# A change to a kernel

A Trainium2 kernel in raw Bass. Each change is traced through the code before it is run; then its result is given, and at the end why.

## The reference

~~~python
import numpy as np
import jax
import jax.numpy as jnp
def _softmax(x, axis=-1):
    return jax.nn.softmax(x, axis=axis)
def _gelu(x):
    return jax.nn.gelu(x, approximate=True)
def _silu(x):
    return jax.nn.silu(x)
def _sigmoid(x):
    return jax.nn.sigmoid(x)
def _layernorm(x, axis=-1, eps=1e-05):
    m = jnp.mean(x, axis=axis, keepdims=True)
    v = jnp.var(x, axis=axis, keepdims=True)
    return (x - m) / jnp.sqrt(v + eps)
def _scatter_add(tgt, idx, src, axis=0):
    return tgt.at[idx].add(src)
def _segment_sum(src, seg, n):
    return jax.ops.segment_sum(src, seg, n)
kernel_name = 'mk_sandwich_d1_jaxref_r8_1efdc5'
def setup_inputs(seed: int=0):
    np.random.seed(seed)
    _w = jnp.asarray
    def _L0_attn_setup():
        import jax, jax.numpy as jnp
        import numpy as np
        K_DIM = 64
        SQRT_K = float(np.sqrt(K_DIM))
        def build_metric(halves, diagonals_nk):
            H, K = diagonals_nk.shape
            iu, ju = np.triu_indices(K, k=1)
            m = jnp.zeros((H, K, K), dtype=halves.dtype).at[:, iu, ju].set(halves)
            m = m + m.transpose(0, 2, 1)
            d = np.arange(K)
            return m.at[:, d, d].set(diagonals_nk)
        key = jax.random.key(seed)
        ks = jax.random.split(key, 6)
        B, W, C, H = (2, 256, 128, 16)
        K = C // H
        return {'in_sequence_bwc': jax.random.normal(ks[0], (B, W, C), dtype=jnp.float32), 'projection_1nck': jax.random.normal(ks[1], (1, H, C, K), dtype=jnp.float32), 'halves': jax.random.normal(ks[2], (H, K * (K + 1) // 2 - K), dtype=jnp.float32), 'diagonals_nk': jax.random.normal(ks[3], (H, K), dtype=jnp.float32), 'mixer_w': jax.random.normal(ks[4], (C, C), dtype=jnp.float32), 'mixer_b': jax.random.normal(ks[5], (C,), dtype=jnp.float32)}
    _L0_attn_in = _L0_attn_setup()
    def _L0_ffn_setup():
        import jax, jax.numpy as jnp
        import numpy as np
        E = 8
        H = 128
        M = 256
        K = 2
        SE = 1
        BSZ, SEQ = (2, 128)
        W_SCALE = 0.02
        key = jax.random.key(seed)
        ks = jax.random.split(key, 9)
        return {'x': jax.random.normal(ks[0], (BSZ, SEQ, H), jnp.float32), 'gate_w': jax.random.normal(ks[1], (E, H), jnp.float32) * W_SCALE, 'beta': jnp.zeros((E,), jnp.float32), 'gate_proj_w': jax.random.normal(ks[2], (E, H, M), jnp.float32) * W_SCALE, 'up_proj_w': jax.random.normal(ks[3], (E, H, M), jnp.float32) * W_SCALE, 'down_proj_w': jax.random.normal(ks[4], (E, M, H), jnp.float32) * W_SCALE, 'shared_gate_w': jax.random.normal(ks[5], (SE, H, M), jnp.float32) * W_SCALE, 'shared_up_w': jax.random.normal(ks[6], (SE, H, M), jnp.float32) * W_SCALE, 'shared_down_w': jax.random.normal(ks[7], (SE, M, H), jnp.float32) * W_SCALE}
    _L0_ffn_in = _L0_ffn_setup()
    _d = {'L0_attn_in_sequence_bwc': _L0_attn_in['in_sequence_bwc'], 'L0_attn_projection_1nck': _L0_attn_in['projection_1nck'], 'L0_attn_halves': _L0_attn_in['halves'], 'L0_attn_diagonals_nk': _L0_attn_in['diagonals_nk'], 'L0_attn_mixer_w': _L0_attn_in['mixer_w'], 'L0_attn_mixer_b': _L0_attn_in['mixer_b'], 'L0_ffn_gate_w': _L0_ffn_in['gate_w'], 'L0_ffn_beta': _L0_ffn_in['beta'], 'L0_ffn_gate_proj_w': _L0_ffn_in['gate_proj_w'], 'L0_ffn_up_proj_w': _L0_ffn_in['up_proj_w'], 'L0_ffn_down_proj_w': _L0_ffn_in['down_proj_w'], 'L0_ffn_shared_gate_w': _L0_ffn_in['shared_gate_w'], 'L0_ffn_shared_up_w': _L0_ffn_in['shared_up_w'], 'L0_ffn_shared_down_w': _L0_ffn_in['shared_down_w']}
    _x0 = _d['L0_attn_in_sequence_bwc']
    _d['L0_attn_in_sequence_bwc'] = jax.random.normal(jax.random.fold_in(jax.random.key(seed), 1), (2, 2048, 128), dtype=_x0.dtype)
    del _x0
    return _d
def reference(L0_attn_in_sequence_bwc, L0_attn_projection_1nck, L0_attn_halves, L0_attn_diagonals_nk, L0_attn_mixer_w, L0_attn_mixer_b, L0_ffn_gate_w, L0_ffn_beta, L0_ffn_gate_proj_w, L0_ffn_up_proj_w, L0_ffn_down_proj_w, L0_ffn_shared_gate_w, L0_ffn_shared_up_w, L0_ffn_shared_down_w):
    def _L0_attn_ref(in_sequence_bwc, projection_1nck, halves, diagonals_nk, mixer_w, mixer_b):
        import jax, jax.numpy as jnp
        import numpy as np
        K_DIM = 64
        SQRT_K = float(np.sqrt(K_DIM))
        def build_metric(halves, diagonals_nk):
            H, K = diagonals_nk.shape
            iu, ju = np.triu_indices(K, k=1)
            m = jnp.zeros((H, K, K), dtype=halves.dtype).at[:, iu, ju].set(halves)
            m = m + m.transpose(0, 2, 1)
            d = np.arange(K)
            return m.at[:, d, d].set(diagonals_nk)
        B, W, C = in_sequence_bwc.shape
        metric_nkk = build_metric(halves, diagonals_nk)
        proj_nck = projection_1nck[0]
        proj_bnwk = jnp.einsum('bwc,nck->bnwk', in_sequence_bwc, proj_nck)
        pm_bnwk = jnp.einsum('bnwk,nkl->bnwl', proj_bnwk, metric_nkk)
        dots_bnww = jnp.einsum('bnwl,bnvl->bnwv', pm_bnwk, proj_bnwk)
        nudged_bnwk = jnp.einsum('bnwv,bnvk->bnwk', dots_bnww, proj_bnwk)
        nudged_bwc = nudged_bnwk.transpose(0, 2, 1, 3).reshape(B, W, C)
        return nudged_bwc @ mixer_w.T + mixer_b
    def _L0_ffn_ref(x, gate_w, beta, gate_proj_w, up_proj_w, down_proj_w, shared_gate_w, shared_up_w, shared_down_w):
        import jax, jax.numpy as jnp
        import numpy as np
        E = 8
        H = 128
        M = 256
        K = 2
        SE = 1
        BSZ, SEQ = (2, 128)
        W_SCALE = 0.02
        B0, S0, H0 = x.shape
        xt = x.reshape(-1, H0)
        B = xt.shape[0]
        logits = xt @ gate_w.T
        _, idx = jax.lax.top_k(logits + beta, K)
        probs = jax.nn.sigmoid(jnp.take_along_axis(logits, idx, axis=-1))
        c = jnp.zeros((B, E), xt.dtype).at[jnp.arange(B)[:, None], idx].add(probs)
        g = jnp.einsum('bh,ehm->bem', xt, gate_proj_w)
        u = jnp.einsum('bh,ehm->bem', xt, up_proj_w)
        h = jax.nn.silu(g) * u
        eo = jnp.einsum('bem,emh->beh', h, down_proj_w)
        combined = jnp.einsum('beh,be->bh', eo, c)
        sg = jnp.einsum('bh,ehm->bem', xt, shared_gate_w)
        su = jnp.einsum('bh,ehm->bem', xt, shared_up_w)
        sh = jax.nn.silu(sg) * su
        shared_out = jnp.einsum('bem,emh->beh', sh, shared_down_w).sum(axis=1)
        return (combined + shared_out).reshape(B0, S0, H0)
    x = L0_attn_in_sequence_bwc
    x = x + _layernorm(_L0_attn_ref(_layernorm(x, axis=-1), L0_attn_projection_1nck, L0_attn_halves, L0_attn_diagonals_nk, L0_attn_mixer_w, L0_attn_mixer_b), axis=-1)
    x = x + _layernorm(_L0_ffn_ref(_layernorm(x, axis=-1), L0_ffn_gate_w, L0_ffn_beta, L0_ffn_gate_proj_w, L0_ffn_up_proj_w, L0_ffn_down_proj_w, L0_ffn_shared_gate_w, L0_ffn_shared_up_w, L0_ffn_shared_down_w), axis=-1)
    return x
_drawn_inputs = setup_inputs
def setup_inputs(seed=0):
    import zlib
    import numpy as np
    out = dict(_drawn_inputs(seed))
    spreads = {'L0_ffn_beta': (0.0, 0.1)}
    factors = {}
    for name, (base, spread) in spreads.items():
        noise = np.random.default_rng([zlib.crc32(name.encode()), seed]).standard_normal(out[name].shape)
        drawn = base * np.exp(spread * noise) if base else spread * noise
        out[name] = jnp.asarray(drawn.astype(out[name].dtype))
    for name, factor in factors.items():
        out[name] = (out[name] * factor).astype(out[name].dtype)
    return out
~~~

## The kernel

This version passes the check below. Parts that the changes do not touch are left out, as marked.

~~~python
from contextlib import ExitStack
import concourse.bass as bass
from concourse import mybir
F32 = mybir.dt.float32
F32R = mybir.dt.float32r
# ... lines 6 to 11 stand in the diff
P = 128
G = 4
EPS = 1e-5
TOPK = 2
def build_sandwich(nc, x, proj, halves, diag, mixer_w, mixer_b, gate_w, beta,
                   wg, wu, wd, sg, su, sd, out):
    B, W, C = x.shape
    H, K = diag.shape
    E, _, M = wg.shape
    MC = M // P
    TPB = W // P
    QS = TPB // G
    STEPS = B * QS
    TILES = B * TPB
    T = B * W
    assert C == P and H * K == P and B == 2 and TOPK * M == 4 * P and STEPS == E
    REGION = T + P
    XN, W0, W1, DEST, ID, PS = 0, P, P + 1, P + 2, P + 3, P + 4
    SENT_ROW = P + 4
    ROW = 2 * P + 4
    ALL_ROWS = E * REGION
    UNROLL = 12
    FIRST = (T + (E - 1) * (P - 1)) // P
    SECOND = FIRST
    SLOTS = FIRST + SECOND
    EARLY = 5
    LATE = FIRST - UNROLL
    assert (EARLY * G * P - E * (P - 1)) // P >= UNROLL
    NOWHERE = ALL_ROWS + P
    SENT = 16 * G
    RING = 24
    GROUPS = -(-SLOTS // UNROLL)
    x_v = x.rearrange("b (p j) c -> p b j c", p=P)
    out_v = out.rearrange("b (p j) c -> p b j c", p=P)
    with ExitStack() as ctx:
        def sb(name, shape, dt=F32):
            return ctx.enter_context(nc.sbuf_tensor(name, shape, dt))
        def sem(name):
            return ctx.enter_context(nc.semaphore(name))
        low_d = nc.dram_tensor("lower_rows", [ALL_ROWS + P, SENT_ROW], F32).ap()
        high_d = nc.dram_tensor("higher_rows", [ALL_ROWS + P, ROW], F32).ap()
        res_d = nc.dram_tensor("token_results", [T, C], F32).ap()
        res_v = res_d.rearrange("(p t) c -> p t c", p=P)
        X = sb("X", [P, B, TPB, C])
        xnT = sb("xnT", [P, B, TPB * P])
        x1 = sb("x1", [P, B, TPB, C])
# ... lines 58 to 61 left out
        down = sb("down", [P, E + 1, MC, C])
        down_nmean = sb("down_nmean", [P, E + 1, MC])
        warm = sb("warm", [P, G * P], BF16)
        ident = sb("ident", [P, P])
# ... lines 66 to 73 left out
        bias_hi = sb("bias_hi", [2, C], F32R)
        bias_2 = sb("bias_2", [2, C], F32R)
# ... lines 76 to 80 left out
        empty_row = sb("empty_row", [P, ROW])
# ... lines 82 to 87 left out
        mix = sb("mix", [P, C])
        mixT = sb("mixT", [P, C])
# ... lines 90 to 97 left out
        gw = sb("gw", [E, C])
# ... lines 99 to 115 left out
        mv3 = [sb(f"mv3_{u}", [P, G, 2]) for u in range(2)]
        src = [sb(f"src{u}", [P, G, SENT_ROW]) for u in range(STEPS)]
        slot = [sb(f"slot{u}", [P, G], U32) for u in range(STEPS)]
        xT = [sb(f"xT{u}", [P, G * P]) for u in range(2)]
        silT = [sb(f"silT{a}", [P, G * P]) for a in range(MC)]
        xn_all = sb("xn_all", [P, 4, G, C])
        xn = [xn_all[:, u] for u in range(4)]
# ... lines 123 to 127 left out
        ix = sb("ix", [P, G, 8], U32)
# ... lines 129 to 143 left out
        step_of = [sb(f"step_of{n}", [1, E]) for n in range(4)]
        upto_e = sb("upto_e", [1, E + 1])
# ... lines 146 to 153 stand in the diff
        row_f = sb("row_f", [1, LATE])
        row_g = sb("row_g", [1, LATE])
        row_i = sb("row_i", [1, SLOTS], I32)
# ... lines 157 to 159 left out
        need_f = sb("need_f", [1, SECOND])
        need_i = sb("need_i", [1, SECOND], I32)
# ... lines 162 to 169 stand in the diff
        hid = [work[:, 2 + v // 2, v % 2, :] for v in range(6)]
        down_junk = work[:, 0, 0, :].rearrange("p (a c) -> p a c", a=MC)
        junk = [work[:, 1 + u].rearrange("p v (i c) -> p (v i) c", c=C) for u in range(2)]
        first_y = X
        bank = [ctx.enter_context(nc.psum_tensor(f"bank{i}", [P, 512], F32)) for i in range(8)]
# ... lines 175 to 185 left out
        xT_ps = ysh_ps = bank[2]
# ... lines 187 to 190 left out
        slot_ps = [bank[n] for n in (1, 3, 4, 5, 6, 7, 0, 2)]
# ... lines 192 to 226 left out
        x1_done = sem("x1_done")
# ... lines 228 to 230 left out
        xt_done = sem("xt_done")
        xT_tr = sem("xT_tr")
# ... lines 233 to 238 left out
        prob_c = sem("prob_c")
# ... lines 240 to 245 stand in the diff
        hid_done = sem("hid_done")
# ... lines 247 to 249 left out
        empty_out = sem("empty_out")
        pads_out = sem("pads_out")
        high_pads = sem("high_pads")
# ... lines 253 to 258 left out
        early_tables = sem("early_tables")
# ... lines 260 to 266 stand in the diff
        slot_mm = sem("slot_mm")
# ... lines 268 to 273 left out
        store_out = [sem(f"store_out{v}") for v in range(RING)]
# ... lines 275 to 286 left out
        def after(eng, s, value):
            if not isinstance(value, int) or value > 0:
                eng.wait_ge(s, value)
        def ring(r):
            return r % RING
        def uses(v):
            return len(range(v, SLOTS, RING))
        def group(j):
            return slice(j * UNROLL, min((j + 1) * UNROLL, SLOTS))
        def length(j):
            return min(UNROLL, SLOTS - j * UNROLL)
        def wait_tables(eng, j):
# ... lines 299 to 302 left out
            if (j + 1) * UNROLL > FIRST:
# ... lines 304 to 306 left out
        def tile(t, s, i):
            return t[:, s // QS, s % QS * G + i, :]
# ... lines 309 to 311 left out
        def _(sp):
# ... lines 313 to 325 left out
            sp.dma_start(gu_f[:, 0:E, M:2 * M], wu.rearrange("e h m -> h e m")).then_inc(gu_in, 16)
            for e in range(E):
                sp.dma_start(down[:, e, :, :], wd[e].rearrange("(a p) h -> p a h", p=P)).then_inc(down_in, 16)
            sp.wait_ge(route_consts, 1)
            sp.dma_start(low_d[ALL_ROWS:ALL_ROWS + P, :], empty_row[:, 0:SENT_ROW]).then_inc(empty_out, 16)
# ... lines 331 to 342 stand in the diff
            for r in range(UNROLL):
                load(r)
            pad_at = [sp.alloc_register(f"pad_at{e}") for e in range(TOPK * E)]
            sp.wait_ge(pad_ready, 1)
            sp.reg_load(pad_at, pad_row[0:1, 0:TOPK * E])
            for e in range(E - 1):
                row = sp.snap(pad_at[e], min_val=0, max_val=ALL_ROWS)
                sp.dma_start(low_d[bass.ds(row, P), :], empty_row[:, 0:SENT_ROW]).then_inc(pads_out, 16)
            sp.wait_ge(row_table, 1)
            sp.wait_ge(rows_out[1], SENT * (STEPS - EARLY))
            sp.wait_ge(empty_out, 32)
            sp.wait_ge(pads_out, 16 * (E - 1))
            for r in range(UNROLL, SLOTS):
                if r % UNROLL == 0:
                    if (r // UNROLL + 1) * UNROLL > FIRST:
                        sp.wait_ge(second_tables, 1)
                    sp.reg_load(first_row[0:length(r // UNROLL)], row_i[0:1, group(r // UNROLL)])
                if r == FIRST:
                    sp.wait_ge(high_pads, 16 * (E - 1))
                if r >= FIRST:
                    b = r - FIRST
                    sp.wait_ge(first_landed, sp.value_load(need_i[0:1, b:b + 1], min_val=UNROLL, max_val=FIRST))
                load(r)
                if RING <= r < RING + E - 1:
                    e = E + 1 + r - RING
                    row = sp.snap(pad_at[e], min_val=0, max_val=ALL_ROWS)
                    sp.dma_start(high_d[bass.ds(row, P), :], empty_row[:]).then_inc(high_pads, 16)
            for v in range(RING):
                sp.wait_ge(store_out[v], 16 * uses(v))
            for s in range(STEPS):
                sp.dma_start(tiles(first_y, s)[:, 0:G // 2], res_v[:, s * G:s * G + G // 2, :]).then_inc(y_in[s], 16)
# ... lines 374 to 378 left out
        def _(gp):
            done = [0]
            def link(ins):
                done[0] += 1
                ins.then_inc(pool_chain, 1)
                gp.wait_ge(pool_chain, done[0])
            nc.gpsimd.memset(mhalf[:], -0.5)
            nc.gpsimd.memset(ucomp[:], 0.0).then_inc(zeroed, 1)
            link(nc.gpsimd.memset(ident[:], 0.0))
            link(nc.gpsimd.affine_select(out=ident[:], in_=ident[:], compare_op=ALU.not_equal, fill=1.0,
                                         base=0, pattern=[[-1, P]], channel_multiplier=1))
            nc.gpsimd.memset(ones_row[:], 1.0)
            nc.gpsimd.tensor_scalar(lower[:], ident[0:2, 0:1], 1.0, None, ALU.subtract)
            nc.gpsimd.tensor_scalar(centre[:], ident[:], 1.0 / P, None, ALU.subtract).then_inc(consts, 1)
# ... lines 393 to 410 left out
            for i in range(STEPS):
                nc.gpsimd.iota(src[i][:, :, ID:ID + 1].rearrange("p i a -> p (i a)").bitcast(I32), pattern=[[1, G]],
                               base=i * G, channel_multiplier=TILES).then_inc(ids_done, 1)
            def ln1(s):
                gp.wait_ge(mv1_done, s + 1)
                nc.gpsimd.tensor_scalar(nmean1[:, s, :], mv1[:, s, :, 0], -1.0, None, ALU.mult)
                gp.wait_ge(vpe1_done, s + 1)
# ... lines 418 to 422 left out
            gp.wait_ge(metric_in, 16 * K)
            nc.gpsimd.tensor_tensor(ubig[:].rearrange("p (h k) -> p h k", h=H),
                                    bc(ucomp[:], 1, [P, H, K]), headmask[:], ALU.mult).then_inc(metric_ready, 1)
            link(nc.gpsimd.tensor_scalar(iddiag[:], ident[:], dcomp[:], None, ALU.mult))
            gp.wait_ge(metric_ready, 1)
# ... lines 428 to 437 left out
            link(nc.gpsimd.memset(empty_row[:], 0.0))
            nc.gpsimd.memset(empty_row[:, DEST:ID + 1].bitcast(I32), NOWHERE).then_inc(route_consts, 1)
            ln1(QS + 1)
            def powers(i, lo=0, hi=2):
                u = i % 2
                if lo == 0:
                    gp.wait_ge(vpe3_done, i + 1)
                    after(gp, xt_done, (i - 1) * G)
                if hi == 2:
                    gp.wait_ge(vpe2_done, i + 2)
                    after(gp, x1_done, i * G)
# ... lines 449 to 451 left out
                else:
# ... lines 453 to 458 stand in the diff
                        src[i][:, n, :], None).then_inc(rows_out[i >= EARLY], 16)
            powers(-1, lo=1)
            ln1(QS + 2)
            powers(0, hi=1)
            powers(0, lo=1)
# ... lines 464 to 468 left out
            def landed(r):
                gp.wait_ge(store_out[ring(r)], 16 * (r // RING + 1))
                gp.sem_inc(first_landed, 1)
            for r in range(FIRST):
                gp.wait_ge(first_done, r + 1)
                nc.gpsimd.indirect_dma_start(
                    high_d, bass.IndirectOffsetOnAxis(ap=rowt[ring(r)][:, DEST:DEST + 1].bitcast(U32), axis=0),
                    rowt[ring(r)][:, :], None, bounds_check=ALL_ROWS - 1, oob_is_err=False
                ).then_inc(store_out[ring(r)], 16)
                if r >= 3:
                    landed(r - 3)
            for r in range(FIRST - 3, FIRST):
                landed(r)
            for r in range(FIRST, SLOTS):
                gp.wait_ge(sum2_done, r - FIRST + 1)
                nc.gpsimd.indirect_dma_start(
                    res_d, bass.IndirectOffsetOnAxis(ap=rowt[ring(r)][:, ID:ID + 1].bitcast(U32), axis=0),
                    rowt[ring(r)][:, PS:PS + P], None, bounds_check=T - 1, oob_is_err=False
                ).then_inc(store_out[ring(r)], 16)
            for n, (s, at, count) in enumerate(units[:ROOT]):
                u = n % 2
                after(gp, sum_done, n - 1)
                gp.wait_ge(sumsq4_done, n + 1)
                nc.gpsimd.tensor_scalar(vpe[u][:, 1, 0:count], sumsq[u][:, 0:count], 1.0 / P, EPS, ALU.mult,
                                        ALU.add).then_inc(ln4_c, 1)
                gp.wait_ge(ln4_c, 2 * n + 1)
# ... lines 495 to 497 left out
        def _(act):
# ... lines 499 to 507 left out
            def normalise(s, first, last):
                if first == 0:
                    act.wait_ge(ln1_done, s + 1)
                    after(act, gram_tr, s - 3)
                for i in range(first, last):
                    nc.scalar.activation(xn[s % 4][:, i, :], tile(X, s, i), ACT.Identity, bias=shift1[:, s, i:i + 1],
                                         scale=rstd1[:, s, i:i + 1]).then_inc(xn_done, 1)
            def weight_copy(n, dst, of):
                act.wait_ge(prep_mm, n)
                nc.scalar.activation(dst[:], of, ACT.Copy).then_inc(prep_sb, 1)
            def gram_copy(b):
                act.wait_ge(gram_done, b + 1)
                nc.scalar.activation(S_sb[b][:], S_ps[b], ACT.Copy).then_inc(chain_sb[b], 1)
            def chain_copy(b, n, dst):
                act.wait_ge(chain_mm[b], n)
                nc.scalar.activation(dst[b][:], chain_ps[b], ACT.Copy).then_inc(chain_sb[b], 1)
            def LT_copy():
                act.wait_ge(LT_mm, 1)
                nc.scalar.activation(LT[:], LT_ps, ACT.Copy).then_inc(LT_sb, 1)
            def squares(i):
                act.wait_ge(attn_mm, i + 1)
                after(act, vpe2_done, i - 1)
                for n in range(G):
                    last = nc.scalar.activation(junk[i % 2][:, n, :], attn_ps[i][:, n * P:(n + 1) * P], ACT.Square,
                                                accum_out=sumsq[i % 2][:, n:n + 1])
                last.then_inc(sumsq_done, 1)
            def xT_copy(i):
                act.wait_ge(xT_tr, i + 1)
                after(act, gu_mm, (i - 1) * MC)
                nc.scalar.activation(xT[i % 2][:], xT_ps[:, :], ACT.Copy).then_inc(xT_sb, 1)
            def tanh(i):
                act.wait_ge(lgb_done, i + 1)
                after(act, prob_c, (i - 1) * 2)
                nc.scalar.activation(th[i % 2][:], lg_ps, ACT.Tanh, scale=0.5).then_inc(th_done, 1)
            def silu(i, a):
                act.wait_ge(gu_mm, i * MC + a + 1)
                after(act, hid_done, (i - 1) * MC + a + 1)
                nc.scalar.activation(silT[a][:], gate_ps[a][:, :], ACT.Silu).then_inc(silu_done, 1)
            def ysh_copy(i):
                act.wait_ge(ysh_mm, i + 1)
                nc.scalar.activation(yshT[:, i, :], ysh_ps[:, :], ACT.Copy).then_inc(ysh_done, 1)
            def centre_down(e, n):
                for a in range(MC):
                    last = nc.scalar.activation(down_junk[:, a, :], down[:, e, a, :], ACT.Copy, scale=-1.0 / C,
                                                accum_out=down_nmean[:, e, a:a + 1])
                last.then_inc(down_c, 1)
                act.wait_ge(down_c, 2 * n + 1)
                for a in range(MC):
# ... lines 556 to 565 stand in the diff
                act.reg_load(gate_of[0:length(j)], exp_i[0:1, group(j)])
            def weight_copy_of(r):
                at = 0
                e = act.snap(gate_of[r % UNROLL], min_val=0, max_val=E - 1)
                nc.scalar.activation(wcur[r % COPIES][:, at:at + M],
                                     gu_f[:, bass.ds(e, 1), at:at + M].rearrange("p a m -> p (a m)"),
                                     ACT.Copy).then_inc(act_cur, 1)
            act.wait_ge(consts, 1)
            nc.scalar.activation(ones_r[:], ones_row[:], ACT.Copy)
# ... lines 575 to 585 left out
            squares(0)
            squares(1)
# ... lines 588 to 593 stand in the diff
            act.wait_ge(shared_in, 48)
            centre_down(E, 0)
            gram_copy(1)
            act.wait_ge(down_in, 16 * E)
# ... lines 598 to 603 stand in the diff
                    chain_copy(1, 3, R_sb)
                    chain_copy(1, 4, A_sb)
# ... lines 606 to 609 left out
                    for a in range(MC):
                        silu(i - 2, a)
# ... lines 612 to 617 stand in the diff
                    weight_copy_of(0)
                tanh(i)
# ... lines 620 to 627 left out
            row_copy(0)
            weight_copy_of(3)
            silu(STEPS - 1, 1)
            row_copy(1)
            def routed(r):
                if r < SLOTS:
# ... lines 634 to 641 stand in the diff
                    weight_copy_of(r + AHEAD)
            ysh_copy(DIRECT - 1)
            row_copy(2)
            for r in range(SLOTS):
                routed(r)
            for v in range(RING):
# ... lines 648 to 652 left out
            for n, (s, at, count) in enumerate(units):
                u = n % 2
                act.wait_ge(z_mm, n + 1)
                after(act, ln4_c, min(n - 1, ROOT) * 2)
                if n >= ROOT + 2:
                    act.wait_ge(newton_c, (n - 1 - ROOT) * 4)
                for i in range(count):
                    last = nc.scalar.activation(junk[u][:, i, :], z_ps[n][:, i * P:(i + 1) * P], ACT.Square,
                                                accum_out=sumsq[u][:, i:i + 1])
                last.then_inc(sumsq4_done, 1)
# ... lines 663 to 667 left out
        def _(dve):
            def stats1(s):
# ... lines 670 to 672 left out
                for i in range(G):
                    dve.wait_ge(st1_w, s * G + i + 1)
                    last = nc.vector.bn_aggr(mv1[:, s, i, :], st1[s % 2][:, i, :])
                last.then_inc(mv1_done, 1)
# ... lines 677 to 717 left out
            def residual(i):
                second_power(i)
                for n in range(G):
                    nc.vector.scalar_tensor_tensor(
                        out=tile(x1, i, n), in0=attn_ps[i][:, n * P:(n + 1) * P],
                        scalar=rstd[(i - 1) % 2][:, 1, n:n + 1], in1=tile(X, i, n), op0=ALU.mult, op1=ALU.add
                    ).then_inc(x1_done, 1)
                for n in range(G):
                    dve.wait_ge(x1_done, i * G + n + 1)
                    nc.vector.bn_stats(st3[i % 2][:, n, :], tile(x1, i, n)).then_inc(st3_w, 1)
                for n in range(G):
                    dve.wait_ge(st3_w, i * G + n + 1)
                    last = nc.vector.bn_aggr(mv3[i % 2][:, n, :], st3[i % 2][:, n, :])
                last.then_inc(mv3_done, 1)
                dve.wait_ge(mv3_done, i + 1)
                after(dve, rstd3_done, i - 1)
# ... lines 734 to 741 stand in the diff
                def link(ins, n):
                    ins.then_inc(choose_c, 1)
# ... lines 744 to 747 left out
                for n in range(G):
                    last = nc.vector.max(mx[:, n, :], lgb[:, n, :])
                link(last, 1)
                for n in range(G):
                    last = nc.vector.max_index(ix[:, n, :], mx[:, n, :], lgb[:, n, :])
                link(last, 2)
# ... lines 754 to 757 left out
                after(dve, prefix_mm, i)
# ... lines 759 to 764 left out
            def places(i):
                dve.wait_ge(prefix_mm, i + 1)
                nc.vector.tensor_tensor(place[:], pre_ps[:, 0:G, :], bc(carry[:], 1, [P, G, TOPK * E]),
                                        ALU.add).then_inc(place_c, 1)
                dve.wait_ge(prob_c, i * 2 + 2)
                nc.vector.tensor_scalar(src[i][:, :, W0:W1 + 1], weight[:], 0.5, 0.5, ALU.mult, ALU.add)
                dve.wait_ge(place_c, i * 3 + 1)
                nc.vector.tensor_tensor(picked[:].rearrange("p i k e -> p i (k e)"),
                                        chosen[:].rearrange("p i k e -> p i (k e)"), place[:], ALU.mult).then_inc(place_c, 1)
                dve.wait_ge(place_c, i * 3 + 2)
                with nc.allow_low_precision(reason="whole numbers below 2 ** 24"):
                    nc.vector.tensor_reduce(slot[i][:], picked[:, :, 0, :], axis=AX.X, op=ALU.add)
                    nc.vector.tensor_reduce(src[i][:, :, DEST:DEST + 1].rearrange("p i a -> p (i a)").bitcast(U32),
                                            picked[:, :, 1, :], axis=AX.X, op=ALU.add).then_inc(src_done, 1)
                nc.vector.tensor_tensor(carry[:], carry[:], pre_ps[:, G, :], ALU.add).then_inc(place_c, 1)
                dve.wait_ge(place_c, i * 3 + 3)
# ... lines 781 to 822 left out
            def table_part(n):
# ... lines 824 to 838 left out
                elif n == 5:
                    nc.vector.tensor_tensor(past, bc(iota_r[:, 0:LATE], 2, [1, LATE, E]), bc(ends[1][:], 1, [1, LATE, E]),
                                            ALU.is_ge).then_inc(tab_c, 1)
                elif n == 6:
                    nc.vector.tensor_tensor(past_s, past, bc(step_of[2][:], 1, [1, LATE, E]),
                                            ALU.mult).then_inc(tab_c, 1)
                elif n == 7:
                    nc.vector.tensor_reduce(row_f[:], past_s, axis=AX.X, op=ALU.add).then_inc(tab_c, 1)
                elif n == 8:
                    nc.vector.scalar_tensor_tensor(out=row_g[:], in0=row_f[:], scalar=taken[:, 0:1], in1=iota_r[:, 0:LATE],
                                                   op0=ALU.add, op1=ALU.add).then_inc(tab_c, 1)
                elif n == 9:
                    nc.vector.tensor_scalar(row_i[:, UNROLL:FIRST], row_g[:], float(E * REGION), None,
                                            ALU.min).then_inc(row_table, 1)
                elif n == 10:
                    nc.vector.tensor_reduce(exp_f[:], past, axis=AX.X, op=ALU.add).then_inc(tab_c, 1)
# ... lines 855 to 897 left out
            def up_copy(r):
                e = dve.snap(up_of[r % UNROLL], min_val=0, max_val=E - 1)
                nc.vector.tensor_copy(wcur[r % COPIES][:, M:2 * M],
                                      gu_f[:, bass.ds(e, 1), M:2 * M].rearrange("p a m -> p (a m)")).then_inc(dve_cur, 1)
# ... lines 902 to 948 left out
            def first_sum(r):
                row = rowt[ring(r)]
                nc.vector.tensor_scalar(row[:, PS:PS + P], slot_ps[r % 8][:, 0:C], row[:, W0:W0 + 1], None,
                                        ALU.mult).then_inc(first_done, 1)
            def second_sum(r):
                row = rowt[ring(r)]
                nc.vector.scalar_tensor_tensor(out=row[:, PS:PS + P], in0=slot_ps[r % 8][:, 0:C], scalar=row[:, W1:W1 + 1],
                                               in1=row[:, PS:PS + P], op0=ALU.mult, op1=ALU.add).then_inc(sum2_done, 1)
# ... lines 957 to 975 left out
            for r in range(SLOTS + BEHIND):
                routed(r)
            for n in range(UNITS + 3):
                if n >= 3:
# ... lines 980 to 1002 left out
                    for i in range(count):
                        last = nc.vector.scalar_tensor_tensor(
                            out=tile(first_y, s, at + i), in0=z_ps[m][:, i * P:(i + 1) * P],
                            scalar=rstd[u][:, 1, i:i + 1], in1=tile(x1, s, at + i), op0=ALU.mult, op1=ALU.add)
                    last.then_inc(sum_done, 1)
        @block.tensor
        def _(pe):
# ... lines 1010 to 1014 left out
            def weights():
                pe.wait_ge(attn_w_in, 48)
                nc.tensor.transpose(WT_ps, Wf, ident[:]).then_inc(prep_mm, 1)
                mm(mixT_ps, mix[:], centre[:], start=True, stop=True).then_inc(prep_mm, 1)
                mm(bias_ps, mixb[:].to_broadcast([P, 2]), centre[:], start=True, stop=True).then_inc(prep_mm, 1)
            def router_weights():
                pe.wait_ge(router_w_in, 32)
                nc.tensor.transpose(gwT_ps, gw[:], ident[0:E, 0:E]).then_inc(prep_mm, 1)
            def gram(s):
                b = s // QS
                for i in range(G):
                    pe.wait_ge(xn_done, s * G + i + 1)
                    last = mm(S_ps[b], xn[s % 4][:, i, :], xn[s % 4][:, i, :], start=s % QS == 0 and i == 0,
                              stop=i == G - 1, skip_group_check=True)
                    if s % QS == QS - 1 and i == G - 1:
                        last.then_inc(gram_done, 1)
                    if i == 0:
                        after(pe, xnT_done, s - 1)
                    last = nc.tensor.transpose(xnT_ps[s % 2][:, i * P:(i + 1) * P], xn[s % 4][:, i, :], ident[:])
                last.then_inc(gram_tr, 1)
# ... lines 1035 to 1037 left out
            def metric_T():
                pe.wait_ge(metric_ready, 1)
                nc.tensor.transpose(ubigT_ps, ubig[:], ident[:]).then_inc(ubigT_mm, 1)
# ... lines 1041 to 1044 left out
            def attention(i):
# ... lines 1046 to 1051 left out
                if i >= 2:
                    pe.wait_ge(x1_done, (i - 1) * G)
                mm(attn_ps[i][:, :], ones_r[:], bc(bias_2[:], 1, [2, G, C]), start=True, stop=False,
                   skip_group_check=True)
                for n in range(G):
                    at = (i % QS * G + n) * P
                    last = mm(attn_ps[i][:, n * P:(n + 1) * P], xnT[:, b, at:at + P], A_sb[b][:], start=False, stop=True,
                              skip_group_check=True)
                last.then_inc(attn_mm, 1)
# ... lines 1061 to 1081 left out
            def rows_T(i):
                for n in range(G):
                    pe.wait_ge(xt_done, i * G + n + 1)
# ... lines 1085 to 1091 stand in the diff
                after(pe, place_c, i * 3)
                for n in range(G):
                    last = mm(lg_ps[:, n, :], xT[i % 2][:, n * P:(n + 1) * P], gwT[:], start=True, stop=True)
                last.then_inc(logits_mm, 1)
            def prefix(i):
# ... lines 1097 to 1099 left out
                for n in range(G):
                    last = mm(pre_ps[:, n + 1:G + 1, :], ones_b[:], bc(mask[:, n, :], 1, [P, G - n, TOPK * E]),
                              start=False, stop=n == G - 1)
                last.then_inc(prefix_mm, 1)
            def shared(i, a, part):
# ... lines 1105 to 1110 left out
                if part == 0:
                    after(pe, silu_done, (i - 1) * MC + a + 1)
                else:
                    after(pe, hid_done, (i - 1) * MC + a + 1)
                at = part * M + a * P
                ps = (gate_ps, up_ps)[part][a]
                last = mm(ps[:, :], gu_f[:, E, at:at + P], xT[i % 2][:], start=True, stop=True)
                if part == 1:
                    last.then_inc(gu_mm, 1)
            def shared_down(i):
# ... lines 1121 to 1124 left out
                after(pe, ysh_done, i)
                for a in range(MC):
                    last = mm(ysh_ps[:, :], down[:, E, a, :], hT[i][a], start=a == 0, stop=a == MC - 1)
                last.then_inc(ysh_mm, 1)
# ... lines 1129 to 1135 left out
            for i in range(1, STEPS):
# ... lines 1137 to 1159 left out
                    shared(i - 1, 1, 0)
                prefix(i)
# ... lines 1162 to 1169 stand in the diff
                    pe.wait_ge(ysh_done, DIRECT)
# ... lines 1171 to 1183 stand in the diff
            def expert(r):
                return bass.ds(pe.snap(experts[r // UNROLL % 2][r % UNROLL], min_val=0, max_val=E - 1), 1)
            def load_experts(j):
                wait_tables(pe, j)
                pe.reg_load(experts[j % 2][0:length(j)], exp_i[0:1, group(j)])
# ... lines 1189 to 1194 stand in the diff
                    for n in range(2 * MC):
                        last = mm(slot_ps[r % 8][:, n * P:(n + 1) * P], wcur[r % COPIES][:, n * P:(n + 1) * P],
                                  xTr[r % 6][:], start=True, stop=True)
# ... lines 1198 to 1205 stand in the diff
                    pe.wait_ge(slot_hid, n + 1)
                    for a in range(MC):
                        last = mm(slot_ps[n % 8][:, 0:C], hid[n % 6][:, a * P:(a + 1) * P], down[:, e, a, :], start=a == 0,
                                  stop=a == MC - 1)
                    last.then_inc(y_mm, 1)
# ... lines 1211 to 1217 stand in the diff
            pe.wait_ge(slot_hid, SLOTS)
            pe.wait_ge(sum2_done, SECOND)
            def add(n, of, start, stop):
                s, at, count = units[n]
                return mm(z_ps[n][:, 0:count * P], ident[:],
                          tiles(of, s)[:, at:at + count].rearrange("p i c -> p (i c)"), start=start, stop=stop,
                          skip_group_check=True)
            def add_shared(n):
                s, at, count = units[n]
                for i in range(at, at + count):
                    part = z_ps[n][:, (i - at) * P:(i - at + 1) * P]
                    if s < DIRECT:
                        mm(part, yshT[:, s, i * P:(i + 1) * P], ident[:], start=i == at, stop=False,
# ... lines 1231 to 1247 left out
def kernel(**inputs):
# ... lines 1249 to 1253 left out
    for name in _INS:
        a = np.ascontiguousarray(inputs[name])
        arrays[f"in_{name}"] = a
        args.append(nc.dram_tensor(f"in_{name}", a.shape, mybir.dt.from_np(a.dtype), kind="ExternalInput").ap())
    shape = inputs[_INS[0]].shape
    args.append(nc.dram_tensor("out_0", shape, F32, kind="ExternalOutput").ap())
# ... lines 1260 to 1262 left out
~~~

## The check

Each version is built for the chip and then run in the instruction-level simulator with its race detector on. The run must end, and the outputs must be finite and agree with the reference within bounds. A version can fail by a data race, a semaphore race, a deadlock, NaN or inf, wrong values, a read of memory that it has not written, or a refusal by the build. The simulator fills memory that was never written with NaN and refuses most reads of bytes that still belong to an earlier tile.

## Change 1, to the kernel above

~~~diff
--- before.py
+++ after.py
@@ -6,6 +6,7 @@
 BF16 = mybir.dt.bfloat16
 I32 = mybir.dt.int32
 U32 = mybir.dt.uint32
+U16 = mybir.dt.uint16
 ALU = mybir.AluOpType
 ACT = mybir.ActivationFunctionType
 AX = mybir.AxisListType
@@ -146,8 +147,8 @@
         taken = sb("taken", [1, E + 1])
         early_past, early_past_s = (sb(f"early_past{n}", [1, UNROLL, E]) for n in range(2))
         early_row = sb("early_row", [1, UNROLL])
-        past, past_s = (xn_all[0:1, 2 * n:2 * n + 2].rearrange("p u i c -> p (u i c)")[:, 0:LATE * E]
-                        .rearrange("p (s e) -> p s e", e=E) for n in range(2))
+        past_t, past_st = (sb(f"past{n}", [1, LATE, E]) for n in range(2))
+        past, past_s = past_t[:], past_st[:]
         past2, past2_s, past2_n = (sb(f"past2_{n}", [1, SECOND, E]) for n in range(3))
         exp_f = sb("exp_f", [1, LATE])
         exp_i = sb("exp_i", [1, SLOTS], I32)
@@ -162,8 +163,13 @@
         rowt = [sb(f"rowt{v}", [P, ROW]) for v in range(RING)]
         COPIES = 6
         AHEAD = 4
+        TURN = 3
         BEHIND = 3
         wcur = [sb(f"wcur{v}", [P, 2 * M]) for v in range(COPIES)]
+        fresh = [wcur[4 + u][:].rearrange("p (i c) -> p i c", c=C) for u in range(2)]
+        TURNED = 16
+        planes = [xn_all[:].rearrange("p u i c -> p (u i) c")[:, v].bitcast(U16).rearrange("p (h t) -> p h t", h=2)
+                  for v in range(TURNED)]
         xTr = [sb(f"xTr{v}", [P, P]) for v in range(6)]
         work = sb("work", [P, 5, 2, M])
         sgate = [work[:, v // 2, v % 2, :] for v in range(4)]
@@ -240,6 +246,7 @@
         prefix_mm = sem("prefix_mm")
         place_c = sem("place_c")
         src_done = sem("src_done")
+        planes_done = sem("planes_done")
         rows_out = [sem(f"rows_out_{n}") for n in ("early", "late")]
         gu_mm = sem("gu_mm")
         silu_done = sem("silu_done")
@@ -260,7 +267,6 @@
         tab2_c = sem("tab2_c")
         second_tables = sem("second_tables")
         row_in = [sem(f"row_in{v}") for v in range(RING)]
-        rowT_tr = sem("rowT_tr")
         xTr_done = sem("xTr_done")
         act_cur = sem("act_cur")
         dve_cur = sem("dve_cur")
@@ -331,12 +337,16 @@
             sp.dma_start(high_d[ALL_ROWS:ALL_ROWS + P, :], empty_row[:]).then_inc(empty_out, 16)
             first_row = [sp.alloc_register(f"first_row{v}") for v in range(UNROLL)]
             def load(r):
+                table = low_d if r < FIRST else high_d
+                after(sp, xTr_done, r + 1 - TURNED)
                 after(sp, store_out[ring(r)], r // RING * 16)
                 row = sp.snap(first_row[r % UNROLL], min_val=0, max_val=ALL_ROWS)
+                sp.dma_start_transpose(planes[r % TURNED], table[bass.ds(row, P), XN:XN + P].bitcast(U16)
+                                       ).then_inc(row_in[ring(r)], 16)
                 if r < FIRST:
                     sp.dma_start(rowt[ring(r)][:, 0:SENT_ROW], low_d[bass.ds(row, P), :]).then_inc(row_in[ring(r)], 16)
                 else:
-                    sp.dma_start(rowt[ring(r)][:, :], high_d[bass.ds(row, P), :]).then_inc(row_in[ring(r)], 16)
+                    sp.dma_start(rowt[ring(r)][:, P:ROW], high_d[bass.ds(row, P), P:ROW]).then_inc(row_in[ring(r)], 16)
             sp.wait_ge(early_tables, 1)
             sp.wait_ge(rows_out[0], SENT * EARLY)
             sp.reg_load(first_row[0:UNROLL], row_i[0:1, group(0)])
@@ -453,6 +463,7 @@
                     ins.then_inc(rstd2_done, 1)
             def scatter(i):
                 gp.wait_ge(src_done, i + 1)
+                gp.wait_ge(planes_done, i + 1)
                 for n in range(G):
                     nc.gpsimd.indirect_dma_start(
                         low_d, bass.IndirectOffsetOnAxis(ap=slot[i][:, n:n + 1], axis=0),
@@ -556,10 +567,16 @@
                     last = nc.scalar.activation(down[:, e, a, :], down[:, e, a, :], ACT.Identity,
                                                 bias=down_nmean[:, e, a:a + 1])
                 last.then_inc(down_c, 1)
+            def halves_apart(i):
+                act.wait_ge(xt_done, (i + 1) * G)
+                nc.scalar.activation(src[i][:, :, XN:XN + P].bitcast(U16).rearrange("p i (h c) -> p i h c", h=2),
+                                     fresh[i % 2].bitcast(U16).rearrange("p i (c h) -> p i h c", h=2),
+                                     ACT.Copy).then_inc(planes_done, 1)
             def row_copy(r):
-                act.wait_ge(rowT_tr, r + 1)
+                act.wait_ge(row_in[ring(r)], r // RING * 32 + 32)
                 after(act, slot_mm, r - 5)
-                nc.scalar.activation(xTr[r % 6][:], slot_ps[r % 8][:, 0:P], ACT.Copy).then_inc(xTr_done, 1)
+                nc.scalar.activation(xTr[r % 6][:].bitcast(U16).rearrange("p (t h) -> p t h", h=2),
+                                     planes[r % TURNED].rearrange("p h t -> p t h"), ACT.Copy).then_inc(xTr_done, 1)
             gate_of = [act.alloc_register(f"gate_of{v}") for v in range(UNROLL)]
             def gate_experts(j):
                 wait_tables(act, j)
@@ -588,6 +605,7 @@
             normalise(5, 0, G)
             squares(2)
             xT_copy(0)
+            halves_apart(0)
             tanh(0)
             normalise(6, 0, G)
             normalise(7, 0, G)
@@ -598,6 +616,7 @@
             for i in range(1, STEPS):
                 if i == 1:
                     xT_copy(1)
+                    halves_apart(1)
                     chain_copy(1, 1, T1)
                     squares(3)
                     tanh(1)
@@ -612,6 +631,7 @@
                 if i + 2 < STEPS:
                     squares(i + 2)
                 xT_copy(i)
+                halves_apart(i)
                 if i == STEPS - 1:
                     act.wait_ge(gu_in, 32)
                     gate_experts(0)
@@ -634,8 +654,8 @@
                     act.wait_ge(slot_mm, r + 1)
                     after(act, slot_hid, r - 3)
                     nc.scalar.activation(sgate[r % 4], slot_ps[r % 8][:, 0:M], ACT.Silu).then_inc(slot_silu, 1)
-                if r + BEHIND < SLOTS:
-                    row_copy(r + BEHIND)
+                if r + TURN < SLOTS:
+                    row_copy(r + TURN)
                 if r + AHEAD < SLOTS:
                     if (r + AHEAD) % UNROLL == 0:
                         gate_experts((r + AHEAD) // UNROLL)
@@ -734,8 +754,10 @@
                 nc.vector.tensor_scalar(vpe[i % 2][:, 0, :], mv3[i % 2][:, :, 1], EPS, None, ALU.add).then_inc(vpe3_done, 1)
             def normalise(i):
                 dve.wait_ge(rstd3_done, i + 1)
+                after(dve, xT_tr, i - 1)
+                after(dve, planes_done, i - 1)
                 for n in range(G):
-                    nc.vector.tensor_scalar(src[i][:, n, XN:XN + P], tile(x1, i, n), mv3[i % 2][:, n, 0:1],
+                    nc.vector.tensor_scalar(fresh[i % 2][:, n, :], tile(x1, i, n), mv3[i % 2][:, n, 0:1],
                                             rstd[i % 2][:, 0, n:n + 1], ALU.subtract, ALU.mult).then_inc(xt_done, 1)
             def choose(i):
                 CH = 4
@@ -1085,7 +1107,7 @@
                     if n == 0:
                         after(pe, xT_sb, i)
                         after(pe, ysh_done, i - 3)
-                    last = nc.tensor.transpose(xT_ps[:, n * P:(n + 1) * P], src[i][:, n, XN:XN + P], ident[:])
+                    last = nc.tensor.transpose(xT_ps[:, n * P:(n + 1) * P], fresh[i % 2][:, n, :], ident[:])
                 last.then_inc(xT_tr, 1)
             def logits(i):
                 pe.wait_ge(xT_sb, i + 1)
@@ -1162,8 +1184,11 @@
                 if i != 2:
                     shared(i - 1, 1, 0)
                 shared(i - 1, 1, 1)
-            def row_T(r):
-                pe.wait_ge(row_in[ring(r)], r // RING * 16 + 16)
+            def free_bank(r):
+                if r == 0:
+                    pe.wait_ge(x1_done, STEPS * G)
+                if r == 1:
+                    pe.wait_ge(place_c, STEPS * 3)
                 if r == 2:
                     pe.wait_ge(hid_done, STEPS * MC)
                 if r == 7:
@@ -1171,13 +1196,8 @@
                 if r >= 8:
                     after(pe, first_done, min(r - 7, FIRST))
                     after(pe, sum2_done, r - 7 - FIRST)
-                nc.tensor.transpose(slot_ps[r % 8][:, 0:P], rowt[ring(r)][:, XN:XN + P], ident[:]).then_inc(rowT_tr, 1)
             shared(STEPS - 1, 0, 0)
             shared(STEPS - 1, 0, 1)
-            pe.wait_ge(x1_done, STEPS * G)
-            row_T(0)
-            pe.wait_ge(place_c, STEPS * 3)
-            row_T(1)
             shared(STEPS - 1, 1, 0)
             shared(STEPS - 1, 1, 1)
             experts = [[pe.alloc_register(f"expert{k}_{v}") for v in range(UNROLL)] for k in range(2)]
@@ -1189,6 +1209,7 @@
             def routed(r):
                 v = r % UNROLL
                 if r < SLOTS:
+                    free_bank(r)
                     pe.wait_ge(xTr_done, r + 1)
                     pe.wait_ge(act_cur, r + 1)
                     pe.wait_ge(dve_cur, r + 1)
@@ -1198,8 +1219,6 @@
                     last.then_inc(slot_mm, 1)
                 if v == 10 and r // UNROLL + 1 < GROUPS:
                     load_experts(r // UNROLL + 1)
-                if r + BEHIND < SLOTS:
-                    row_T(r + BEHIND)
                 if r >= BEHIND:
                     n = r - BEHIND
                     e = expert(n)
@@ -1211,7 +1230,6 @@
             shared_down(DIRECT - 1)
             load_experts(0)
             pe.wait_ge(down_c, 2 * (E + 1))
-            row_T(2)
             for r in range(SLOTS + BEHIND):
                 routed(r)
             pe.wait_ge(ysh_done, DIRECT)
~~~

### Trace

1. The diff, hunk by hunk.
- `U16` is named.
- `past`/`past_s` leave `xn_all` for their own `[1, LATE, E]` buffers.
- `TURN = 3`; `fresh` views `wcur[4]`, `wcur[5]`; sixteen U16 `planes` view `xn_all`.
- `planes_done` is added and `rowT_tr` removed.
- `load(r)` gains a DMA transpose into `planes[r % 16]`, a wait on `xTr_done`, and a shorter second-pass load.
- `scatter` waits for `planes_done`.
- ACT gains `halves_apart`; `row_copy` reads planes, not PSUM.
- DVE `normalise` writes `fresh` behind two waits; PE `rows_T` reads `fresh`.
- PE loses `row_T` and keeps its waits for the banks in `free_bank`.

2. Sizes. W = 2048 gives TPB = 16, QS = 4, STEPS = 8, T = 4096. FIRST = (4096 + 7·127)//128 = 38, LATE = 26, SLOTS = 76, UNROLL = 12. Each `past` buffer is 26·8·4 = 832 bytes a partition, about 1.6 KiB for the pair. Growth is small and the total cannot be formed. `xn_all` holds 4·4 = 16 planes of 128 fp32, or 256 U16, so `(h t)` with h = 2 gives t = 128. `wcur` has 2M = 512 fp32, which is `[P, 4, 128]` for `fresh`.

3. Is the bit arithmetic right? `halves_apart` reads fresh as `(c h)` and writes `(h c)`: U16 columns 0..127 of a row are the low halves, 128..255 the high halves. The transpose of rows t gives plane[c, h, t]. `row_copy` writes xTr as `(t h)` from `p t h`, so word t of partition c has both halves again. ScalarE computes in fp32, and a whole number up to 65535 is exact there, so Copy from U16 to U16 loses nothing. Each operand has at most three free dimensions and lies in SBUF, so the narrow PSUM write rule is not met.

4. Is the transpose legal? The Trainium skill's DMA page asks for an HWDGE issuer, 2-byte elements, an SBUF destination, a partition count that is a multiple of 16, and 32-byte alignment. The issuer is `sp`, U16 is two bytes, 128 is a multiple of 16, and plane offsets are 512 bytes apart. That page lists bf16 and fp16 as the 2-byte types; transposition moves elements without arithmetic. All transposes come from `sp`, so the warning about two transposing streams is not met. Whether the builder takes a 3-D output is not shown.

5. May planes be written over `xn`? First trip: load(0..11) fills `xn_all` u = 0..2. SP first passes `sp.wait_ge(rows_out[0], SENT * EARLY)`. That covers scatter(4), which needs planes_done 5, hence `halves_apart(4)`, xt_done for step 4, residual(4) and attention(4). Attention(4) uses `A_sb[1]`, which follows the last gram of batch 1. That gram lies in gram(7), after gram(4..6) on PE. Steps 4, 5 and 6 are the last users of u = 0, 1, 2, so their reads are over. Planes 12..15 (u = 3, step 7) start at r = 12, past `rows_out[1]` too. The former table use of these bytes is gone. Closed by the `rows_out` wait.

6. Reuse of planes. load(16) waits xTr_done ≥ 1, so row_copy(0) has read plane 0. load(40) waits 25: rows 0..24 copied, and the plane's last user is row 24. load(75) waits 60, its last user being row 59. The count is exact.

7. `row_in`. Two DMAs now add 32 per use, and the only printed wait asks for `r // RING * 32 + 32`: 32 at r = 0, 64 at r = 24, 128 at r = 75. Only the full sum of both can satisfy it. The next use of the ring slot waits for `store_out`, which follows that row's sums and so its `row_copy`. DVE's reads of W0 and PS follow through xTr_done, slot_mm and y_mm. No wait can be met by a mixture.

8. Does the short load leave bytes missing? For r ≥ 38 rowt receives P:ROW, which covers W1, ID and PS; the final store reads PS and uses ID. For r < 38 the load still brings 0:SENT_ROW and `first_sum` writes PS, so the whole-row store to `high_d` has every byte. Columns XN of `high_d` therefore carry the separated halves, as the second transpose expects. Pad rows are zero in either layout.

9. `fresh` reuse. normalise(2) waits xT_tr ≥ 1 and planes_done ≥ 1, the two readers of step 0; normalise(7) waits for 6 and 6, the readers of step 5. Exact. Could this lock? At ACT trip k, for k from 2 to 5, `squares(k + 2)` comes before halves_apart(k). It needs attention(k + 2), hence residual(k), and never normalise(k + 2). normalise(k + 1) needs halves_apart(k − 1), one trip earlier. No cycle appears in the printed lines.

10. `fresh` against weight copies. Copies 0..3 use other buffers. ACT writes wcur[4] at routed(0) through `weight_copy_of(4)`, after its own halves_apart(7) and after `xT_copy(7)` waited for xT_tr 8. On DVE the up_copy call sites are left out. places(7) waits prob_c 16, which rests on tanh(7), behind halves_apart(7) in ACT's FIFO. A copy issued after that is ordered.

11. The PE banks. `free_bank(r)` is called before the matmuls of row r: x1_done for bank 1 at r = 0, place_c for bank 3, hid_done at r = 2. At r = 8 first_done ≥ 1 frees row 0's bank; at r = 75 sum2_done ≥ 30 frees row 67. y_mm(r − 8) was issued at trip r − 5, so no wait looks forward. Each former wait for a bank still stands, at a later point.

12. Can odd bit patterns hurt? `src` XN now pairs low halves, so as fp32 words some are NaN patterns; about one pair in 256 has an all-ones exponent. The scatter, the row loads and the `high_d` store carry these F32-declared bytes. No printed compute instruction reads them as fp32: first_sum and second_sum touch PS, W0 and W1, and row_copy reads U16. DMA copies only move them. A finiteness check applied to each copied F32 buffer would object, which is the main doubt.

13. Weighing. Ordering, counts and the rebuilding of the bits all close. The riskiest new access is the transpose into `planes`, closed by `after(sp, xTr_done, r + 1 - TURNED)` and the `rows_out` wait. The forecast is a pass; next in likelihood is NaN patterns met on the way, then a refusal of the transpose's form.

Verdict before the run: it passes the check (chance of passing: 62 in 100).

### Result

The version produced NaN or inf.

~~~text
NonfiniteError: src0 has 37 nan elements, 0.2189867424242424%
~~~

## Trying a fix

Step 12 found this. `src0` counts 37 NaNs in about 16896 words, one `[P, SENT_ROW]` piece that `scatter(0)` reads as F32 after `halves_apart`. A repair must carry mixed halves as integers in every DMA that moves XN: scatter, first load, `high_d` store.

~~~diff
--- before.py
+++ after.py
@@ -345,5 +345,6 @@
                                        ).then_inc(row_in[ring(r)], 16)
                 if r < FIRST:
-                    sp.dma_start(rowt[ring(r)][:, 0:SENT_ROW], low_d[bass.ds(row, P), :]).then_inc(row_in[ring(r)], 16)
+                    sp.dma_start(rowt[ring(r)][:, 0:SENT_ROW].bitcast(I32),
+                                 low_d[bass.ds(row, P), :].bitcast(I32)).then_inc(row_in[ring(r)], 16)
                 else:
                     sp.dma_start(rowt[ring(r)][:, P:ROW], high_d[bass.ds(row, P), P:ROW]).then_inc(row_in[ring(r)], 16)
@@ -467,6 +468,6 @@
                 for n in range(G):
                     nc.gpsimd.indirect_dma_start(
-                        low_d, bass.IndirectOffsetOnAxis(ap=slot[i][:, n:n + 1], axis=0),
-                        src[i][:, n, :], None).then_inc(rows_out[i >= EARLY], 16)
+                        low_d.bitcast(I32), bass.IndirectOffsetOnAxis(ap=slot[i][:, n:n + 1], axis=0),
+                        src[i][:, n, :].bitcast(I32), None).then_inc(rows_out[i >= EARLY], 16)
             powers(-1, lo=1)
             ln1(QS + 2)
@@ -484,6 +485,6 @@
                 gp.wait_ge(first_done, r + 1)
                 nc.gpsimd.indirect_dma_start(
-                    high_d, bass.IndirectOffsetOnAxis(ap=rowt[ring(r)][:, DEST:DEST + 1].bitcast(U32), axis=0),
-                    rowt[ring(r)][:, :], None, bounds_check=ALL_ROWS - 1, oob_is_err=False
+                    high_d.bitcast(I32), bass.IndirectOffsetOnAxis(ap=rowt[ring(r)][:, DEST:DEST + 1].bitcast(U32), axis=0),
+                    rowt[ring(r)][:, :].bitcast(I32), None, bounds_check=ALL_ROWS - 1, oob_is_err=False
                 ).then_inc(store_out[ring(r)], 16)
                 if r >= 3:
~~~

Both ends of each patched DMA become I32, so no cast arises and the bytes, counts and space stay as they were. The second load keeps its F32 view of finite columns P:ROW, so W1 and PS are still checked there. The new risk is an indirect DMA that refuses a bitcast DRAM operand. The run stopped early, so the transposes into `planes` and the reuse of `xn_all` are still untried and may hide a second fault. Chance of passing: 77 in 100.

The patched version passed the check.

The pass confirms that the build takes the bitcast DRAM operands and that this check finds no second fault. The six bitcasts, two on each of three DMAs, were not tested singly, and nothing ran on a chip. The same bytes move, so the patch only quiets the check. W0 and W1 lose their finiteness test in the three patched DMAs, and PS loses it in the `high_d` store; the second load, still F32, tests all three. "`scatter(0)` reads" is likely only: the message names no instruction. "every DMA that moves XN" leaves out the transposes, already U16.

## Why change 1 failed

The deciding rule, which the message and the repair bear out, is that a DMA source read through a float view is tested for finiteness. Before the change, `normalise` wrote finite fp32 values straight into `src`. On a chip, the Trainium skill's DMA page calls the default operation a memcpy and ties casts to differing dtypes, so only the checker objects to these words.

The trace in hindsight. Step 12 reached the mechanism and its rate, and even wrote "A finiteness check applied to each copied F32 buffer would object". Just before that it leaned on "No printed compute instruction reads them as fp32" and "DMA copies only move them", and it left the check as a doubt. Both statements hold for the printed code, but they describe harm to values, whereas the check also fails NaN met on the way. Step 13 therefore ranked NaN second behind a pass, and it called the transpose the riskiest new access when the fault lay in the copies that read these bytes through F32 views.

The dtypes settled the point. `sb` and both DRAM tensors default to or name F32, `src[i][:, n, :]` carries no bitcast, and the index operands of the later stores from `rowt` do carry `.bitcast(U32)`. Taking the rate one step further, 64 words × 128 rows / 256 gives about 32 NaN or inf patterns in each of the scatter's DMAs, which is close to certain failure and not a residual doubt.

The other printed counts stand on recounting: plane reuse at 16, `row_in` at 32 per use, and `fresh` waits of 6 at step 7. The patched version changes none of them, and it passed with the transpose that step 4 left partly open unchanged.

To carry over. When a change stores rearranged bit pieces in a buffer declared as a float, multiply the chance of an all-ones exponent by the element count and check the dtype under which every later DMA, not only every compute instruction, reads it.
